# A change to a kernel

A Trainium2 kernel in Tile for eight cores. Each change is traced through the code before it is run; then its result is given, and at the end why.

## The inputs

From the reference program:

~~~python
kernel_name = 'mk_macaron_d1_jaxref_r4_e87e2b'
~~~

The reference program's inputs, by name, type and shape, before any split over the cores:

~~~text
L0_attn_x: bfloat16 [16, 512, 256]
L0_attn_Wq: bfloat16 [256, 1024]
L0_attn_bq: bfloat16 [1024]
L0_attn_Wkv: bfloat16 [256, 2048]
L0_attn_bkv: bfloat16 [2048]
L0_attn_Wo: bfloat16 [1024, 256]
L0_attn_bo: bfloat16 [256]
L0_ffn_slot_query: bfloat16 [1, 16, 256]
L0_ffn_d_Wq: bfloat16 [256, 256]
L0_ffn_d_Wk: bfloat16 [256, 256]
L0_ffn_d_Wv: bfloat16 [256, 256]
L0_ffn_d_Wo: bfloat16 [256, 256]
L0_ffn_d_bq: bfloat16 [256]
L0_ffn_d_bk: bfloat16 [256]
L0_ffn_d_bv: bfloat16 [256]
L0_ffn_d_bo: bfloat16 [256]
L0_ffn_c_Wq: bfloat16 [256, 256]
L0_ffn_c_Wk: bfloat16 [256, 256]
L0_ffn_c_Wv: bfloat16 [256, 256]
L0_ffn_c_Wo: bfloat16 [256, 256]
L0_ffn_c_bq: bfloat16 [256]
L0_ffn_c_bk: bfloat16 [256]
L0_ffn_c_bv: bfloat16 [256]
L0_ffn_c_bo: bfloat16 [256]
L0_ffn_e_ln_g: bfloat16 [16, 256]
L0_ffn_e_ln_b: bfloat16 [16, 256]
L0_ffn_e_W1: bfloat16 [16, 256, 1024]
L0_ffn_e_b1: bfloat16 [16, 1024]
L0_ffn_e_Wg: bfloat16 [16, 256, 1024]
L0_ffn_e_bg: bfloat16 [16, 1024]
L0_ffn_e_W2: bfloat16 [16, 1024, 256]
L0_ffn_e_b2: bfloat16 [16, 256]
~~~

## The kernel

This version passes the check below. Parts that the changes do not touch are left out, as marked.

~~~python
import contextlib
import numpy as np
import ml_dtypes
import concourse.bass as bass
from concourse import mybir
from concourse.replica_groups import get_cc_xor_peer_info
F32 = mybir.dt.float32
BF16 = mybir.dt.bfloat16
F16 = mybir.dt.float16
ACT = mybir.ActivationFunctionType
ALU = mybir.AluOpType
AX = mybir.AxisListType
GROUPS = [list(range(8))]
EXP_SET = "natural_log_exp_and_others"
ALL8 = ("core_a", "core_b", "hbm")
def input_shard_spec():
    spec = {"L0_attn_x": (ALL8, None, None)}
    for n, nd in (("ln_g", 2), ("ln_b", 2), ("W1", 3), ("b1", 2), ("Wg", 3), ("bg", 2), ("W2", 3), ("b2", 2)):
        spec["L0_ffn_e_" + n] = (ALL8,) + (None,) * (nd - 1)
    return spec
C_ID, C_NEG, C_BDM, C_SEL, C_FIRST = np.cumsum([0, 128, 128, 8, 16]).tolist()
C_BS, C_OBD, C_EX, C_CAUS, C_COS, C_SIN, C_END = np.cumsum([C_FIRST, 512, 128, 1024, 128, 512, 512]).tolist()
def _consts():
    p = np.arange(128)
    c = np.zeros((128, C_END), np.float32)
    c[:, C_ID:C_NEG] = np.eye(128)
    c[:, C_NEG:C_BDM] = -np.eye(128)
    c[:, C_BDM:C_SEL] = (p[:, None] // 16) == np.arange(8)[None, :]
    c[:, C_SEL:C_FIRST] = (p[:, None] % 16) == np.arange(16)[None, :]
    c[:, C_BS:C_OBD] = (p[:, None] == np.arange(512)[None, :] // 16) & (np.arange(512)[None, :] % 16 < 8)
    c[:, C_OBD:C_EX] = (p[:, None] // 16) == (p[None, :] // 16)
    c[:, C_CAUS:C_COS] = p[:, None] <= p[None, :]
    ang = (10000.0 ** (-2.0 * (p % 32) / 64.0))[:, None] * np.arange(512)[None, :]
    c[:, C_COS:C_SIN] = np.cos(ang)
    c[:, C_SIN:C_END] = np.where((p % 64) < 32, -1.0, 1.0)[:, None] * np.sin(ang)
    ex = c[:, C_EX:C_CAUS].reshape(128, 4, 2, 8, 16)
    for t in range(4):
        for i in range(2):
            for h in range(8):
                ex[t * 16 + 8 * i + h, t, i, h, :] = -1.0
    return c.astype(ml_dtypes.bfloat16)
class Bank:
    def __init__(self, tc):
        self.tc, self.first = tc, None
    def mm(self, out, lhsT, rhs, stop=False):
        nc = self.tc.nc
        i = nc.tensor.matmul(out, lhsT=lhsT, rhs=rhs, start=self.first is None, stop=stop, skip_group_check=True)
        if self.first is None:
            self.first = i
        else:
            self.tc.add_manual_dep(
                i.ins, self.first.ins.name,
                mybir.DependencyInfo(mybir.DependencyClass.NoSync, mybir.DependencyReason.DATA),
                reason="bank clear first",
            )
        return i
def kernel(tc, ins, outs):
    nc = tc.nc
    out = outs[0]
    I = {k[3:]: v.ap() if hasattr(v, "ap") and callable(v.ap) else v for k, v in ins.items()}
    consts_d = nc.inline_tensor(_consts(), name="consts")
    with tc.sbuf_pool(name="w", bufs=1) as W, tc.sbuf_pool(name="a", bufs=1) as A, \
            tc.sbuf_pool(name="tl", bufs=2) as TL, tc.sbuf_pool(name="t", bufs=1) as T, \
            tc.psum_pool(name="ps", bufs=2) as PS:
        def big():
            return PS.tile([128, 2, 512], F32, name="s", bufs=2)
        def otile():
            return PS.tile([128, 2, 512], F32, name="o", bufs=1)
        def gt(shape, dt=F32):
            return PS.tile(shape, dt, name="g", bufs=2)
        def bank():
            return Bank(tc)
        first = contextlib.ExitStack()
        HP = first.enter_context(tc.sbuf_pool(name="hp", bufs=1, reuse_waits="tile"))
        nc.scalar.preload_act_table_set(EXP_SET)
        x0 = [A.tile([128, 4, 256], BF16, name="x0_%d" % b) for b in range(2)]
        xd = I["attn_x"].rearrange("b (t p) d -> p b t d", p=128)
        cst = W.tile([128, C_END], BF16, name="cst")
        def load2(name, cols, eng, pool=W):
            t = pool.tile([128, 2, cols], BF16, name="w_" + name)
            eng.dma_start(out=t[:], in_=I[name].rearrange("(k p) n -> p k n", p=128))
            return t
        R_DQ, R_DV, R_DBO, R_N1 = 0, 2, 4, 6
        R_G, R_B, R_B2, R_CQ, R_CK, R_CV, R_BQ, R_BK, R_BV, R_N = (6 + np.cumsum([0, 4, 4, 4, 2, 2, 2, 8, 8, 8])).tolist()
        stg1 = A.tile([R_N1, 128], BF16, name="stg1")
        stg = A.tile([R_N - R_N1, 128], BF16, name="stg")
        cols = lambda nm: I[nm].rearrange("(r c) -> r c", c=128)
        ecols = lambda nm: I[nm].rearrange("e (r c) -> (e r) c", c=128)
        SY = nc.sync
        SY.dma_start(out=x0[0][:], in_=xd[:, 0])
        SY.dma_start(out=cst[:, 0:C_FIRST], in_=consts_d[:, 0:C_FIRST])
        dWk = load2("ffn_d_Wk", 256, SY, HP)
        slot = A.tile([16, 256], BF16, name="slot")
# ... lines 94 to 105 left out
        cWq = load2("ffn_c_Wq", 256, SY)
        eb = W.tile([32, 128], BF16, name="eb")
# ... lines 108 to 110 left out
        eW1 = W.tile([128, 2, 2, 1024], BF16, name="eW1")
        eWg = W.tile([128, 2, 2, 1024], BF16, name="eWg")
        eW2 = W.tile([128, 2, 8, 256], BF16, name="eW2")
        SY.dma_start(out=eW1[:], in_=I["ffn_e_W1"].rearrange("e (k p) f -> p e k f", p=128))
        SY.dma_start(out=eWg[:], in_=I["ffn_e_Wg"].rearrange("e (k p) f -> p e k f", p=128))
        cbo = A.tile([128, 256], BF16, name="cbo")
# ... lines 117 to 123 left out
        wqk = W.tile([128, 2, 2, 1024], BF16, name="wqk")
        SY.dma_start(out=wqk[:, 0], in_=I["attn_Wq"].rearrange("(k p) n -> p k n", p=128))
        SY.dma_start(out=wqk[:, 1], in_=wkv[:, :, 0:1024])
        aWv = W.tile([128, 2, 1024], BF16, name="aWv")
        SY.dma_start(out=aWv[:], in_=wkv[:, :, 1024:2048])
        aWo = W.tile([128, 8, 256], BF16, name="aWo")
        SY.dma_start(out=aWo[:], in_=I["attn_Wo"].rearrange("(k p) n -> p k n", p=128))
        abo = A.tile([1, 256], BF16, name="abo")
# ... lines 132 to 142 left out
        ident16 = W.tile([128, 128], F16, name="ident16")
        ident32 = W.tile([128, 128], F32, name="ident32")
        sel32 = W.tile([128, 16], F32, name="sel32")
# ... lines 146 to 148 left out
        epst = W.tile([128, 1], F32, name="epst")
        nc.vector.memset(epst[:], 1e-5)
        onet = W.tile([128, 1], F32, name="onet")
        nc.vector.memset(onet[:], 1.0)
        mean32 = W.tile([128, 128], F32, name="mean32")
        nc.vector.memset(mean32[:], 1.0 / 256.0)
        def split(pool, name, src, hp, eng=None, **kw):
            hi = pool.tile(list(src.shape), F16, name=name + "h", **kw)
            (eng or nc.vector.tensor_copy)(out=hi[:], in_=src)
            if not hp:
                return [hi]
            lo = pool.tile(list(src.shape), F16, name=name + "l", **kw)
            nc.vector.tensor_tensor(out=lo[:], in0=src, in1=hi[:], op=ALU.subtract)
            return [hi, lo]
        def terms(a, b):
            return [(x, y) for i, x in enumerate(a) for j, y in enumerate(b) if i + j < 2]
        def rstd_of(var_ap, n, name):
            ln = TL.tile([128, n], F32, name="ln" + name)
            p = var_ap.shape[0]
            nc.scalar.activation(out=ln[0:p], in_=var_ap, func=ACT.Ln, bias=epst[0:p, :])
            rs = TL.tile([128, n], F32, name="rs" + name)
            nc.scalar.activation(out=rs[0:p], in_=ln[0:p], func=ACT.Exp, scale=-0.5)
            return rs
        def layernorm_T(x, xnT, hp, pool=TL, ps=gt):
            dt = F32 if hp else xnT[0].dtype
            xn = pool.tile([128, 4, 256], dt, name="xn%d" % hp, bufs=1)
            def scale():
                st = TL.tile([128, 4, 6], F32, name="st")
                mv = TL.tile([128, 4, 2], F32, name="mv")
                for t in range(4):
                    nc.vector.bn_stats(out=st[:, t, :], in_=x[:, t, :])
                for t in range(4):
                    nc.vector.bn_aggr(out=mv[:, t, :], in_=st[:, t, :])
                rs = rstd_of(mv[:, :, 1], 4, "a")
                nb = TL.tile([128, 4], F32, name="nb")
                nc.vector.scalar_tensor_tensor(out=nb[:], in0=mv[:, :, 0], scalar=-1.0, in1=rs[:], op0=ALU.mult, op1=ALU.mult)
                for t in range(4):
                    if t % 2 == 0:
                        nc.scalar.activation(out=xn[:, t, :], in_=x[:, t, :], func=ACT.Identity,
                                             bias=nb[:, t:t + 1], scale=rs[:, t:t + 1])
                    else:
                        nc.vector.tensor_scalar(out=xn[:, t, :], in0=x[:, t, :], scalar1=rs[:, t:t + 1],
                                                scalar2=nb[:, t:t + 1], op0=ALU.mult, op1=ALU.add)
            def turn():
                idt = {F32: ident32, F16: ident16}.get(dt)
                idt = ident if idt is None else idt[:]
                if hp:
                    for k in range(2):
                        tp = ps([128, 512], F32)
                        for t in range(4):
                            nc.tensor.transpose(tp[:, t * 128:(t + 1) * 128], xn[:, t, k * 128:(k + 1) * 128], idt)
                        nc.scalar.copy(out=xnT[0][:, k, :], in_=tp[:])
                        nc.vector.tensor_tensor(out=xnT[1][:, k, :], in0=tp[:], in1=xnT[0][:, k, :], op=ALU.subtract)
                else:
                    for k, copy in enumerate((nc.vector.tensor_copy, nc.scalar.copy)):
                        tp = ps([128, 512], dt)
                        for t in range(4):
                            nc.tensor.transpose(tp[:, t * 128:(t + 1) * 128], xn[:, t, k * 128:(k + 1) * 128], idt)
                        copy(out=xnT[0][:, k, :], in_=tp[:])
            return [scale, turn]
        def exchange(dst, src):
            with tc.collective(replica_groups=GROUPS, shared_outs=[dst[:]], sems=1) as cc:
                (recv,) = cc.sems
                inc = cc.remote_dma_broadcast_einops(dst[:], src[:], remote_sem=recv, rearrange="R p S f -> S p R f")
                cc.wait_inc(recv, inc, acquire=[dst[:]])
        B2 = range(2)
        def first_attention(x, b, xnT, hp, pool, VdL, S, ps=gt):
            np_ = 2 if hp else 1
            dAp = dA[:np_]
            mx = T.tile([128, 2], F16, name="mx", bufs=2)
            PT = [(T, pool)[n].tile([128, 4, 256], F16, name="PT%d" % n, bufs=2) for n in range(np_)]
            U = T.tile([128, 2, 128], F32, name="U", bufs=2)
            attn = S["attn"] = T.tile([128, 2, 16], F32 if hp else F16, name="attn%d" % hp, bufs=2)
            def peak():
                for i in range(2):
                    sp = ps([128, 512])
                    for k in range(2):
                        nc.tensor.matmul(sp[:], lhsT=dA[0][:, k, i * 128:(i + 1) * 128], rhs=xnT[0][:, k, :],
                                         start=k == 0, stop=k == 1)
                    nc.vector.tensor_reduce(out=mx[:, i:i + 1], in_=sp[:], axis=AX.X, op=ALU.max)
# ... lines 229 to 243 left out
            def weigh():
                sb_ = big()
                for t2 in range(2):
# ... lines 247 to 257 left out
                    if hp:
                        P32 = pool.tile([128, 2, 256], F32, name="P32", bufs=2)
# ... lines 260 to 264 left out
            def mix():
                op = ps([128, 2, 129])
                rr = T.tile([128, 2], F32, name="rr", bufs=2)
# ... lines 268 to 281 left out
            def gather_heads():
                ap_ = ps([128, 2, 16])
                for i in range(2):
                    nc.tensor.matmul(ap_[:, i, :], lhsT=U[:, i, :], rhs=sel32[:], start=True, stop=True)
                for i in range(2):
                    nc.vector.tensor_scalar(out=attn[:, i, :], in0=ap_[:, i, :], scalar1=bias[:, R_DV + i:R_DV + i + 1],
                                            scalar2=None, op0=ALU.add)
            return layernorm_T(x, xnT, hp, pool, ps) + [peak, values, weigh, mix, gather_heads]
        def send_slots(S, hp, ps=gt):
            np_ = 2 if hp else 1
            attnT = split(T, "attnT", S["attn"][:], True) if hp else [S["attn"]]
            ops = ps([128, 2, 16])
            bk = bank()
            for k in range(2):
                for i in range(2):
                    for n in range(np_):
                        bk.mm(ops[:, k, :], dWo[:, i, k * 128:(k + 1) * 128], attnT[n][:, i, :], stop=i == 1 and n == np_ - 1)
            o_s = T.tile([128, 8, 4], F32, name="o_s", bufs=2)
            nc.vector.tensor_tensor(out=o_s[:].rearrange("p r (k e) -> p k r e", k=2),
                                    in0=ops[:].rearrange("p k (r e) -> p k r e", e=2),
                                    in1=dcT[:].rearrange("p r k e -> p k r e"), op=ALU.add)
            S["o_r"] = A.tile([128, 8, 4], F32, name="o_r", bufs=2)
            exchange(S["o_r"], o_s)
        def experts(S, hp, ps=gt):
# ... lines 306 to 308 left out
            def slot_norm():
                o_r = S["o_r"]
                orv = o_r[:].rearrange("p r (k e) -> p r k e", k=2)
                sq = T.tile([128, 8, 4], F32, name="sq")
# ... lines 313 to 319 left out
                m2 = T.tile([128, 16], F32, name="m2")
                var = T.tile([128, 16], F32, name="var")
                lnv = T.tile([128, 16], F32, name="lnv")
                rs = T.tile([128, 16], F32, name="rsx")
                cg = T.tile([128, 8, 4], F32, name="cg")
# ... lines 325 to 334 left out
                hT = tl["hT"] = T.tile([128, np_, 8, 2, 2], F16, name="hT%d" % hp)
                hp_ = [hT[:, n].rearrange("p r k e -> p (r k e)") for n in range(np_)]
                if hp:
                    h32 = T.tile([128, 8, 4], F32, name="h32")
# ... lines 339 to 344 left out
                obT = tl["obT"] = T.tile([128, 8, 4], F32, name="obT")
                nc.gpsimd.tensor_tensor(out=obT[:].rearrange("p r y -> p (r y)"), in0=o_r[:].rearrange("p r y -> p (r y)"),
                                        in1=flat(rep_["b2"]), op=ALU.add)
            def up():
                hT = tl["hT"]
                zp = tl["z"] = ps([128, 512 if hp else 256])
                zp = zp[:].rearrange("p (w e f n c) -> p w e f n c", w=2, e=2, f=8, n=np_)
                bk = bank()
                bk.mm(zp.rearrange("p w e f n c -> p (w e f) (n c)"), eb[:], bsel.rearrange("p (m c) -> p m c", c=16)[:, :, 0:8 * np_])
                for w, Wt in enumerate((eW1, eWg)):
                    for e in range(2):
                        for f in range(8):
                            for k in range(2):
                                bk.mm(zp[:, w, e, f], Wt[:, e, k, f * 128:(f + 1) * 128], hT[:, :, :, k, e], stop=k == 1)
            def silu():
                zp = tl["z"]
                if hp:
                    z = T.tile([128, 256], F32, name="z")
# ... lines 363 to 369 left out
                u = T.tile([128, 2, 128], F32, name="u")
                uf = u[:].rearrange("p w c -> p (w c)")
                nc.scalar.activation(out=uf, in_=zf, func=ACT.Exp, scale=-1.0)
                nc.scalar.activation(out=uf, in_=uf, func=ACT.Ln, bias=onet[:])
                nc.scalar.activation(out=uf, in_=uf, func=ACT.Exp, scale=-1.0)
                nc.vector.tensor_tensor(out=uf, in0=zf, in1=uf, op=ALU.mult)
                ug = tl["ug"] = T.tile([128, np_, 2, 8, 8], F16, name="ug%d" % hp)
                gf = [ug[:, n].rearrange("p e f c -> p (e f c)") for n in range(np_)]
                if hp:
                    ug32 = T.tile([128, 128], F32, name="ug32")
# ... lines 380 to 384 left out
            def down():
                ug = tl["ug"]
                yp = gt([128, 2, 2, np_, 8])
                bk = bank()
                for e in range(2):
                    for f in range(8):
                        for k in range(2):
                            bk.mm(yp[:, k, e], eW2[:, e, f, k * 128:(k + 1) * 128], ug[:, :, e, f, :], stop=f == 7)
                y_s = T.tile([128, 8, 4], F32, name="y_s", bufs=2)
                yo = y_s[:].rearrange("p r m -> p m r")
                yv = yp[:].rearrange("p k e n r -> p (k e) n r")
                for n in range(np_):
                    nc.vector.tensor_tensor(out=yo, in0=yv[:, :, n], in1=yo if n else tl["obT"][:].rearrange("p r m -> p m r"), op=ALU.add)
                S["y_r"] = A.tile([128, 8, 4], F32, name="y_r", bufs=2)
                exchange(S["y_r"], y_s)
            return [slot_norm, up, silu, down]
        def project_q(xnT, hp, S, ps=gt):
            np_ = 2 if hp else 1
            qT = S["qT"] = [A.tile([128, 2, 512], F16, name="qT%d" % n, bufs=2) for n in range(np_)]
            def run():
                for i in range(2):
                    qp = ps([128, 512])
                    for k in range(2):
                        for n in range(np_):
                            nc.tensor.matmul(qp[:], lhsT=cWq[:, k, i * 128:(i + 1) * 128], rhs=xnT[n][:, k, :],
                                             start=k == 0 and n == 0, stop=k == 1 and n == np_ - 1)
                    bq = bias[:, R_CQ + i:R_CQ + i + 1]
                    nc.scalar.activation(out=qT[0][:, i, :], in_=qp[:], func=ACT.Identity, bias=bq)
                    if hp:
                        nc.vector.scalar_tensor_tensor(out=qT[1][:, i, :], in0=qp[:], scalar=bq, in1=qT[0][:, i, :],
                                                       op0=ALU.add, op1=ALU.subtract)
            return run
        def second_attention(S, b, x, x_out, hp):
            np_ = 2 if hp else 1
            tl = {}
            def keys_values():
                yv = S["y_r"][:].rearrange("p r (k e) -> p k r e", k=2)
                oT = [T.tile([128, 2, 16], F16, name="oT%d" % n) for n in range(np_)]
                ov_ = [t[:].rearrange("p k (r e) -> p k r e", e=2) for t in oT]
                nc.vector.tensor_copy(out=ov_[0], in_=yv)
                if hp:
                    nc.vector.tensor_tensor(out=ov_[1], in0=yv, in1=ov_[0], op=ALU.subtract)
                kvp = gt([128, 2, 2, 16])
                bk = bank()
                for w, Wt in enumerate((cWk, cWv)):
                    for i in range(2):
                        for k in range(2):
                            for n in range(np_):
                                bk.mm(kvp[:, w, i, :], Wt[:, k, i * 128:(i + 1) * 128], oT[n][:, k, :], stop=k == 1 and n == np_ - 1)
                k32 = T.tile([128, 2, 16], F32 if hp else F16, name="k32_%d" % hp)
                v16 = T.tile([128, 2, 16], F16, name="v16")
                for w, r0, sc, dst in ((0, R_CK, 0.25, k32), (1, R_CV, 1.0, v16)):
                    for i in range(2):
                        nc.vector.tensor_scalar(out=dst[:, i, :], in0=kvp[:, w, i, :],
                                                scalar1=bias[:, r0 + i:r0 + i + 1], scalar2=sc, op0=ALU.add, op1=ALU.mult)
                kk = split(T, "kk", k32[:], True) if hp else [k32]
                def blocks(eng, nm, src):
                    t = T.tile([128, 2, 128], F16, name=nm)
                    eng.tensor_tensor(out=t[:].rearrange("p i (h s) -> p i h s", h=8),
                                      in0=src[:].unsqueeze(2).broadcast_to([128, 2, 8, 16]),
                                      in1=bdm.unsqueeze(1).unsqueeze(3).broadcast_to([128, 2, 8, 16]), op=ALU.mult)
                    return t
                tl["k"] = [blocks(nc.vector, "BDk%d" % n, kk[n]) for n in range(np_)]
                tl["v"] = blocks(nc.gpsimd, "BDv", v16)
            def row_max():
                s1 = big()
                s1v = s1[:].rearrange("p a (t c) -> p (a t) c", t=2)
                for t in range(4):
                    for i in range(2):
                        nc.tensor.matmul(s1v[:, t, i * 128:(i + 1) * 128],
                                         lhsT=S["qT"][0][:, i, t * 128:(t + 1) * 128], rhs=tl["k"][0][:, i, :],
                                         start=True, stop=True)
                    if t % 2 == 1:
                        a = t // 2
                        nc.vector.tensor_reduce(out=mx2[:, b, 32 * a:32 * a + 32],
                                                in_=s1[:, a].rearrange("p (n s) -> p n s", s=16), axis=AX.X, op=ALU.max)
            def max_T():
                mp = gt([128, 128], F16)
                nc.tensor.transpose(mp[:], mx2[:, b, :], ident16[:])
                mT = tl["mT"] = T.tile([128, 128], F16, name="mT")
                nc.vector.tensor_copy(out=mT[:], in_=mp[:])
                vop = gt([128, 2, 256])
                for i in range(2):
                    nc.tensor.matmul(vop[:, i, :], lhsT=tl["v"][:, i, :], rhs=cWo[:, i, :], start=True, stop=True)
                VO = tl["VO"] = T.tile([128, 2, 256], F16, name="VO")
                nc.vector.scalar_tensor_tensor(out=VO[:], in0=vop[:], scalar=0.5, in1=cbo[:].unsqueeze(1).broadcast_to([128, 2, 256]),
                                               op0=ALU.mult, op1=ALU.add)
            def probs():
                P = tl["P"] = T.tile([128, 2, 512], F16, name="PTc")
                s2 = big()
                for i in range(2):
                    bk = bank()
                    for bd_, q_ in terms(tl["k"], S["qT"]):
                        bk.mm(s2[:, i, :], bd_[:, i, :], q_[:, i, :])
                    for t in range(4):
                        bk.mm(s2[:, i, t * 128:(t + 1) * 128], expd[:, t, i, :], tl["mT"][:], stop=t == 3)
                    nc.scalar.activation(out=P[:, i, :], in_=s2[:, i, :], func=ACT.Exp)
            def normalise():
                P = tl["P"]
                lp = big()
                for i in range(2):
                    nc.tensor.matmul(lp[:, i, :], lhsT=onesBD, rhs=P[:, i, :], start=True, stop=True)
                    lnl = T.tile([128, 512], F32, name="lnl")
                    nc.scalar.activation(out=lnl[:], in_=lp[:, i, :], func=ACT.Ln)
                    rl = T.tile([128, 512], F16, name="rl", bufs=2)
                    nc.scalar.activation(out=rl[:], in_=lnl[:], func=ACT.Exp, scale=-1.0)
                    nc.vector.tensor_tensor(out=P[:, i], in0=P[:, i], in1=rl[:], op=ALU.mult)
            def finish():
                xp = big()
                for t2 in range(2):
                    bk = bank()
                    for i in range(2):
                        for tt in range(2):
                            t = 2 * t2 + tt
                            bk.mm(xp[:, t2, tt * 256:(tt + 1) * 256], tl["P"][:, i, t * 128:(t + 1) * 128], tl["VO"][:, i, :],
                                  stop=i == 1)
                    sl = slice(2 * t2, 2 * t2 + 2)
                    nc.vector.tensor_tensor(out=x_out[:, sl, :], in0=xp[:, t2, :].rearrange("p (t d) -> p t d", t=2),
                                            in1=x[:, sl, :], op=ALU.add)
            return [keys_values, row_max, max_T, probs, normalise, finish]
        def alt(shape, dt=F32):
            t = big()
            n = int(np.prod(shape[1:]))
            v = t[:].rearrange("p a c -> p (a c)")
            if dt != F32:
                v = v.bitcast(dt)
            v = v[:, 0:n]
            return v if len(shape) == 2 else v.rearrange("p (a c) -> p a c", a=shape[1])
        x1 = [A.tile([128, 4, 256], F32, name="x1_%d" % b) for b in B2]
        S1 = [{}, {}]
# ... lines 515 to 517 left out
        slotT = HP.tile([128, 2, 16], BF16, name="slotT")
# ... lines 519 to 523 left out
        dWkT = HP.tile([128, 2, 256], BF16, name="dWkT")
        nc.vector.tensor_copy(out=dWkT[:], in_=wps[:])
        bias = W.tile([128, R_N], F32, name="bias")
# ... lines 527 to 529 left out
        qps = gt([128, 2, 16])
# ... lines 531 to 534 left out
        qT16 = HP.tile([128, 2, 16], F32, name="qT16")
# ... lines 536 to 538 left out
        BDq = HP.tile([128, 2, 128], F32, name="BDq")
# ... lines 540 to 547 left out
        for k in range(2):
            for i in range(2):
                for n, part in enumerate(BDq2):
                    bk.mm(aps[:, k, i * 128:(i + 1) * 128], dWkT[:, i, k * 128:(k + 1) * 128], part[:, i, :], stop=n == 1)
        dA = split(W, "dA", aps[:], True)
        Vd = [W.tile([128, 4, 2, 129], F16, name="Vd%d" % b) for b in B2]
        VdL = [HP.tile([128, 4, 2, 128], F16, name="VdL%d" % b) for b in B2]
        for b in B2:
            nc.gpsimd.memset(Vd[b][:, :, :, 128:129].rearrange("p t i o -> p (t i o)"), 1.0)
        dcT = W.tile([128, 8, 2, 2], F32, name="dcT")
        for k in range(2):
            nc.gpsimd.tensor_scalar(
                out=dcT[:, :, k], in0=slotT[:, k, :].rearrange("p (r e) -> p r e", e=2),
                scalar1=bias[:, R_DBO + k:R_DBO + k + 1], scalar2=None, op0=ALU.add)
        bps = gt([128, R_N - R_N1], BF16)
        nc.tensor.transpose(bps[:], stg[:], ident[0:R_N - R_N1, 0:R_N - R_N1])
        nc.vector.tensor_copy(out=bias[:, R_N1:R_N], in_=bps[:])
        rep_ = {}
        for nm, r0 in (("g", R_G), ("b", R_B), ("b2", R_B2)):
            rep_[nm] = W.tile([128, 8, 2, 2], F32, name="rep" + nm)
            for k in range(2):
                nc.gpsimd.tensor_copy(out=rep_[nm][:, :, k],
                                      in_=bias[:, r0 + k:r0 + 4:2].unsqueeze(1).broadcast_to([128, 8, 2]))
        mx2 = W.tile([128, 2, 128], F16, name="mx2")
        nc.gpsimd.memset(mx2[:], 0.0)
        nc.gpsimd.tensor_scalar(out=cbo[:], in0=cbo[:], scalar1=1.0 / 32.0, scalar2=None, op0=ALU.mult)
        xnT = [[A.tile([128, 2, 512], F16, name="xnT%d" % n, bufs=2) for n in range(2)] for b in B2]
        d0 = first_attention(x0[0], 0, xnT[0], True, HP, VdL[0], S1[0])
        d1 = first_attention(x0[1], 1, xnT[1], True, HP, VdL[1], S1[1], alt)
        e0, e1 = (experts(S1[b], True, ps) for b, ps in enumerate((gt, alt)))
        c0, c1 = (second_attention(S1[b], b, x0[b], x1[b], True) for b in B2)
        q0 = project_q(xnT[0], True, S1[0])
        q1 = project_q(xnT[1], True, S1[1], alt)
        s0 = lambda: send_slots(S1[0], True)
        s1 = lambda: send_slots(S1[1], True, alt)
        def warm(k, src):
            wp = otile()
            for _ in range(k):
                nc.tensor.matmul(wp[:, 0, :], lhsT=ident, rhs=src, start=True, stop=True)
        def run(fs, src):
            for f in fs:
                if isinstance(f, int):
                    warm(f, src)
                else:
                    f()
        THREE = {mybir.EngineType.PE, mybir.EngineType.DVE, mybir.EngineType.Activation}
        d0[0]()
        d0[1]()
        with tc.manual_schedule(engines=THREE):
            run((d0[2], d1[0], d0[3], d0[4], d1[1], d0[5], d0[6], q0, s0, d1[2], d1[3], e0[0], d1[4], e0[1], e0[2], d1[5],
                 e0[3], d1[6], s1, 2), eW1[:, 0, 0, 0:512])
        xn1T = [A.tile([128, 2, 512], BF16, name="xn1T%d" % b) for b in B2]
        n0, n1 = (layernorm_T(x1[b], [xn1T[b]], False) for b in B2)
        with tc.manual_schedule(engines=THREE):
            run((c0[0], 3, c0[1], 2, c0[2], c0[3], e1[0], c0[4], e1[1], c0[5], n0[0], 4, n0[1]),
                eW1[:, 0, 0, 0:512])
        first.close()
        x2 = [A.tile([128, 4, 256], F32, name="x2_%d" % b) for b in B2]
        Rall = [A.tile([128, 8, 2, 4], F32, name="Rall%d" % b) for b in B2]
        xn2T = [[A.tile([128, 2, 512], F16, name="xnT0", bufs=2)] for b in B2]
        x3 = [A.tile([128, 4, 256], BF16, name="x0_%d" % b) for b in B2]
        S2 = [{}, {}]
        OFF = [0, 512, 896, 1152, 1280]
        def qk_project(b, c, w, qk):
            pp = gt([128, 512])
            for k in range(2):
                nc.tensor.matmul(pp[:], lhsT=wqk[:, w, k, bass.ds(128 * c, 128)], rhs=xn1T[b][:, k, :], start=k == 0, stop=k == 1)
            nc.scalar.activation(out=qk[:, w, :], in_=pp[:], func=ACT.Identity, bias=bias[:, bass.ds((R_BQ, R_BK)[w] + c, 1)])
        def swap_halves(qs, qk):
            for h in range(4):
                g = h ^ 1
                nc.sync.dma_start(out=qs[32 * h:32 * h + 32], in_=qk[32 * g:32 * g + 32])
        def rotate(qr, qk, qs):
            nc.vector.tensor_tensor(out=qk[:], in0=qk[:], in1=cosT.unsqueeze(1).broadcast_to([128, 2, 512]), op=ALU.mult)
            nc.vector.tensor_tensor(out=qs[:], in0=qs[:], in1=sinT.unsqueeze(1).broadcast_to([128, 2, 512]), op=ALU.mult)
            nc.vector.tensor_tensor(out=qr[:], in0=qk[:], in1=qs[:], op=ALU.add)
        def v_project(Va, b, t, hf):
            vp = gt([128, 512])
            for k in range(2):
                nc.tensor.matmul(vp[:], lhsT=xn1T[b][:, k, t * 128:(t + 1) * 128],
                                 rhs=aWv[:, k, 512 * hf:512 * hf + 512], start=k == 0, stop=k == 1)
            nc.vector.tensor_copy(out=Va[:, t, 8 * hf:8 * hf + 8, 0:64], in_=vp[:].rearrange("p (h d) -> p h d", h=8))
        def to_OT(dst, c, Os):
            tp = gt([128, 512], BF16)
            for i in range(4):
                nc.tensor.transpose(tp[:, i * 128:(i + 1) * 128], Os[:, i].rearrange("p h d -> p (h d)"), ident)
            nc.vector.tensor_scalar(out=dst, in0=tp[:], scalar1=bias[:, bass.ds(R_BV + c, 1)], scalar2=None, op0=ALU.add)
        def out_begin(OT, cs):
            xp = big()
            bks = [bank(), bank()]
            for t in range(4):
                bks[t // 2].mm(xp[:, t // 2, (t % 2) * 256:(t % 2) * 256 + 256], causal[0:1, :], abo[:])
            out_more(OT, cs, xp, bks)
            return xp, bks
        def out_more(OT, cs, xp, bks):
            for t in range(4):
                for c in cs:
                    bks[t // 2].mm(xp[:, t // 2, (t % 2) * 256:(t % 2) * 256 + 256], OT[:, c, t * 128:(t + 1) * 128], aWo[:, c, :],
                                   stop=c == 7)
        def out_end(b, xp):
            for t2 in range(2):
                sl = slice(2 * t2, 2 * t2 + 2)
                nc.vector.tensor_tensor(out=x2[b][:, sl, :], in0=xp[:, t2, :].rearrange("p (t d) -> p t d", t=2),
                                        in1=x1[b][:, sl, :], op=ALU.add)
        def count_safe(b):
            R_ = Rall[b][:].rearrange("p c h i -> p (c h i)")
            hi_ok = TL.tile([128, 64], F32, name="hi_ok", bufs=1)
            nc.vector.tensor_scalar(out=hi_ok[:], in0=R_, scalar1=1e25, scalar2=None, op0=ALU.is_le)
            ok = TL.tile([128, 64], F32, name="ok", bufs=1)
            nc.vector.scalar_tensor_tensor(out=ok[:], in0=R_, scalar=1e-25, in1=hi_ok[:], op0=ALU.is_ge, op1=ALU.mult)
            okc = TL.tile([128, 2], F32, name="okc", bufs=1)
# ... lines 659 to 662 left out
            oki = TL.tile([1, 1], mybir.dt.int32, name="oki", bufs=2)
            nc.vector.tensor_copy(out=oki[:], in_=okp[0:1, :])
            return oki
        def with_max(b, oki, OT):
            n_ok = nc.values_load(oki[0:1, 0:1], min_val=0, max_val=128)
            with tc.If(n_ok < 128, preferred_fallthrough_block=False):
                with tc.sbuf_pool(name="tb%d" % b, bufs=1) as TB:
                    Vb = TB.tile([128, 4, 128], BF16, name="Vb")
                    qk = TB.tile([128, 2, 512], BF16, name="qkb")
                    qs = TB.tile([128, 2, 512], BF16, name="qsb")
                    qr = TB.tile([128, 2, 512], BF16, name="qrb")
                    Os = TB.tile([128, 4, 2, 64], BF16, name="Osb")
                    with tc.For_i(0, 8, 1) as c:
                        vp = gt([128, 512])
                        for t in range(4):
                            for k in range(2):
                                nc.tensor.matmul(vp[:, t * 128:(t + 1) * 128], lhsT=xn1T[b][:, k, t * 128:(t + 1) * 128],
                                                 rhs=aWv[:, k, bass.ds(128 * c, 128)], start=k == 0, stop=k == 1)
                        nc.vector.tensor_copy(out=Vb[:].rearrange("p t d -> p (t d)"), in_=vp[:])
                        for w in range(2):
                            qk_project(b, c, w, qk)
                        swap_halves(qs, qk)
                        rotate(qr, qk, qs)
                        for i in range(4):
                            for hh in range(2):
                                hs = slice(64 * hh, 64 * hh + 64)
                                sp = gt([128, 512])
                                nc.tensor.matmul(sp[:], lhsT=qr[hs, 0, i * 128:(i + 1) * 128], rhs=qr[hs, 1, :], start=True, stop=True)
                                sm = TB.tile([128, 512], F32, name="sm")
                                nc.vector.tensor_copy(out=sm[:], in_=sp[:])
                                nc.gpsimd.affine_select(out=sm[:], in_=sm[:], pattern=[[-1, 512]], compare_op=ALU.is_ge,
                                                        fill=-3.0e38, base=128 * i, channel_multiplier=1)
                                nm = TB.tile([128, 1], F32, name="nm")
                                nc.vector.tensor_reduce(out=nm[:], in_=sm[:], axis=AX.X, op=ALU.max)
                                nc.vector.tensor_scalar(out=sm[:], in0=sm[:], scalar1=nm[:], scalar2=None, op0=ALU.subtract)
                                ls = TB.tile([128, 1], F32, name="ls")
                                nc.scalar.activation(out=sm[:], in_=sm[:], func=ACT.Exp, scale=0.125, accum_out=ls[:])
                                lr = TB.tile([128, 1], F32, name="lr")
                                nc.vector.reciprocal(out=lr[:], in_=ls[:])
                                pn = TB.tile([128, 512], BF16, name="pn")
                                nc.vector.tensor_scalar(out=pn[:], in0=sm[:], scalar1=lr[:], scalar2=None, op0=ALU.mult)
                                tp = gt([128, 512], BF16)
                                for j in range(i + 1):
                                    nc.tensor.transpose(tp[:, j * 128:(j + 1) * 128], pn[:, j * 128:(j + 1) * 128], ident)
                                pt = TB.tile([128, 512], BF16, name="pt")
                                nc.vector.tensor_copy(out=pt[:, 0:128 * (i + 1)], in_=tp[:, 0:128 * (i + 1)])
                                op = gt([128, 64])
                                for j in range(i + 1):
                                    nc.tensor.matmul(op[:], lhsT=pt[:, j * 128:(j + 1) * 128], rhs=Vb[:, j, 64 * hh:64 * hh + 64],
                                                     start=j == 0, stop=j == i)
                                nc.vector.tensor_copy(out=Os[:, i, hh, :], in_=op[:])
                        to_OT(OT[:, bass.ds(c, 1), :].rearrange("p o t -> p (o t)"), c, Os)
                    xp, _ = out_begin(OT, range(8))
                    out_end(b, xp)
        od = out.rearrange("(r b) (t p) d -> b r p t d", b=2, p=128)
        pieces = ((0, 2), (2, 4))
        def gather(b, every):
            with tc.collective(replica_groups=GROUPS, shared_outs=[every[:]], sems=len(pieces), stream="gather",
                               alternate_barrier_sems=True) as cc:
                for (t0, t1), sem in zip(pieces, cc.sems):
                    dst = every[:, :, t0 * 256:t1 * 256]
                    for arm in tc.SwitchCoreId([mybir.EngineType.Pool], n=128):
                        me = arm.logical % 8
                        if me == 0:
                            if t0 == 0:
                                cc.wait_entry_barrier(synchronizes=[every[:]])
                            total = sum(bin(get_cc_xor_peer_info(arm.logical + r, r).peer_dma_mask).count("1") for r in range(1, 8))
                            cc.wait_inc(sem, total, acquire=[dst])
                        else:
                            to = get_cc_xor_peer_info(arm.logical, me)
                            cc.remote_dma(dst[:, me, :], x3[b][:, t0:t1, :].rearrange("p t d -> p (t d)"), remote_sem=sem,
                                          pid=to.peer_pid, routing_id=to.peer_routing_id, dma_engine_mask=to.peer_dma_mask)
        def store(b, every):
            ev = every[:].rearrange("p r (t d) -> p r t d", d=256)
            for t0, t1 in pieces:
                nc.sync.dma_start(out=od[b, 0, :, t0:t1], in_=x3[b][:, t0:t1, :])
                for t in range(t0, t1):
                    nc.sync.dma_start(out=od[b, 1:8, :, t].rearrange("r p d -> p r d"), in_=ev[:, 1:8, t])
        def clear(every):
            for r in range(8):
                nc.gpsimd.memset(every[:, r, :], 0.0)
        with tc.sbuf_pool(name="ta", bufs=2, reuse_waits="tile") as TA:
            Va = [TA.tile([128, 4, 16, 65], BF16, name="Va%d" % b, bufs=1) for b in B2]
            OTs = {}
            U_ = [(b, c) for b in range(2) for c in range(8)]
            st = {}
            def proj(u, w):
                if u < 16:
                    if w == 0:
                        st["qk", u] = TA.tile([128, 2, 512], BF16, name="qk", bufs=4)
                    qk_project(*U_[u], w, st["qk", u])
                    if w == 1:
                        st["qs", u] = TA.tile([128, 2, 512], BF16, name="qs", bufs=3)
                        swap_halves(st["qs", u], st["qk", u])
            def rot(u):
                if u < 16:
                    st["qr", u] = TA.tile([128, 2, 512], BF16, name="qr", bufs=3)
                    rotate(st["qr", u], st.pop(("qk", u)), st.pop(("qs", u)))
            def scores(u, js):
                if u >= 16:
                    return
                if js[0] == 0:
                    st["P", u] = TA.tile([128, 2, 1280], BF16, name="P")
# ... lines 766 to 775 left out
            def mask(u, j):
                if u < 16:
                    step = OFF[j + 1] - OFF[j]
                    if OFF[j] + 2 * step <= 1280:
                        v = st["P", u][:, :, OFF[j]:OFF[j] + 2 * step].rearrange("p h (a c) -> p h a c", a=2)[:, :, :, 0:128]
                        nc.gpsimd.tensor_tensor(out=v, in0=v, in1=causal.unsqueeze(1).unsqueeze(1).broadcast_to([128, 2, 2, 128]),
                                                op=ALU.mult)
                    else:
                        for jj in (j, j + 1):
                            v = st["P", u][:, :, OFF[jj]:OFF[jj] + 128]
                            nc.gpsimd.tensor_tensor(out=v, in0=v, in1=causal.unsqueeze(1).broadcast_to([128, 2, 128]), op=ALU.mult)
            def pv(u, i0, i1):
# ... lines 788 to 799 left out
                if i1 == 4:
                    ov = op[:, :, 0:260].rearrange("p h (i c) -> p h i c", c=65)
                    nc.vector.reciprocal(out=Rall[b][:, c], in_=ov[:, :, :, 64])
                    Os = st["Os", u] = TA.tile([128, 4, 2, 64], BF16, name="Os")
                    nc.vector.tensor_tensor(out=Os[:].rearrange("p i h d -> p h i d"), in0=ov[:, :, :, 0:64],
                                            in1=Rall[b][:, c].unsqueeze(3).broadcast_to([128, 2, 4, 64]), op=ALU.mult)
            def tr(u):
                if 0 <= u < 16:
                    b, c = U_[u]
                    if c == 0:
                        OTs[b] = TA.tile([128, 8, 512], BF16, name="OT", bufs=1)
# ... lines 811 to 819 left out
            vs = [(b, t, hf) for b in B2 for hf in range(2) for t in range(4)]
            def vstep(k=1):
                for _ in range(k):
                    if vs:
                        v_project(Va[vs[0][0]], *vs.pop(0))
            aside = []
            def side(k=1):
                for _ in range(k):
                    if aside:
                        f = aside.pop(0)
                        if f:
                            f()
            def step(n):
                scores(n, (0,))
                proj(n + 3, 0)
                rot(n + 2)
                side()
                scores(n, (1,))
                mask(n, 0)
                pv(n - 1, 0, 2)
                proj(n + 3, 1)
                side()
                scores(n, (2, 3))
                mask(n, 2)
                pv(n - 1, 2, 4)
                tr(n - 2)
                if n == 9:
                    st["oki"] = count_safe(0)
                side()
                vstep(2 if n < 2 else 0 if n < 5 else 1 if n < 7 else 2)
            for b in B2:
                nc.vector.memset(Va[b][:, :, :, 64:65].rearrange("p t i o -> p (t i o)"), 1.0)
            with tc.manual_schedule(engines=THREE):
                proj(0, 0)
                proj(0, 1)
                proj(1, 0)
                proj(1, 1)
                proj(2, 0)
                proj(2, 1)
                e1[2]()
                vstep(2)
                e1[3]()
                vstep(1)
                rot(0)
                vstep(1)
                rot(1)
            aside += [q1, c1[0], None, c1[1], None, c1[2], c1[3], None, c1[4], None, c1[5], n1[0], None, None, n1[1]]
            with tc.manual_schedule(engines={mybir.EngineType.PE}):
                for n in range(10):
                    step(n)
            assert not aside
            with_max(0, st["oki"], OTs[0])
            d = first_attention(x2[0], 0, xn2T[0], False, TL, None, S2[0])
            e = experts(S2[0], False)
            c0 = second_attention(S2[0], 0, x2[0], x3[0], False)
            aside += [d[0], None, d[1], project_q(xn2T[0], False, S2[0]), d[2], d[3], d[4], None, d[5], None, d[6],
                      lambda: send_slots(S2[0], False), None, None, e[0], None, e[1], e[2], None, e[3], None, None, c0[0]]
            with tc.manual_schedule(engines={mybir.EngineType.PE}):
                for n in range(10, 18):
                    step(n)
                assert not aside
            oki = count_safe(1)
            with_max(1, oki, OTs[1])
        with tc.sbuf_pool(name="ev", bufs=1, reuse_waits="tile") as EV:
            every = [EV.tile([128, 8, 1024], BF16, name="every%d" % b) for b in B2]
            for ev in every:
                clear(ev)
            d = first_attention(x2[1], 1, xn2T[1], False, TL, None, S2[1], alt)
            with tc.manual_schedule(engines={mybir.EngineType.PE}):
                d[0]()
                c0[1]()
                c0[2]()
                d[1]()
                c0[3]()
                d[2]()
                c0[4]()
                d[3]()
                d[4]()
                c0[5]()
                gather(0, every[0])
                d[5]()
                d[6]()
                send_slots(S2[1], False)
                store(0, every[0])
                project_q(xn2T[1], False, S2[1])()
                for f in experts(S2[1], False) + second_attention(S2[1], 1, x2[1], x3[1], False):
                    f()
            gather(1, every[1])
            store(1, every[1])
~~~

## The check

Each version is built for the chip and then run in the instruction-level simulator with its race detector on. The run must end, and the outputs must be finite and agree with the reference within bounds. A version can fail by a data race, a semaphore race, a deadlock, NaN or inf, wrong values, a read of memory that it has not written, or a refusal by the build. The simulator fills memory that was never written with NaN and refuses most reads of bytes that still belong to an earlier tile. Tile gives a tile its slot at its first write; tiles of one tag take their slots in the order in which the code first writes them, while other ready work may be reordered; a deadlock over slots is found when the kernel is built.

## Change 1, to the kernel above

~~~diff
--- before.py
+++ after.py
@@ -58,6 +58,7 @@
     nc = tc.nc
     out = outs[0]
     I = {k[3:]: v.ap() if hasattr(v, "ap") and callable(v.ap) else v for k, v in ins.items()}
+    zeros_d = nc.inline_tensor(np.zeros((128, 1024), ml_dtypes.bfloat16), name="zeros")
     consts_d = nc.inline_tensor(_consts(), name="consts")
     with tc.sbuf_pool(name="w", bufs=1) as W, tc.sbuf_pool(name="a", bufs=1) as A, \
             tc.sbuf_pool(name="tl", bufs=2) as TL, tc.sbuf_pool(name="t", bufs=1) as T, \
@@ -401,19 +402,23 @@
         def project_q(xnT, hp, S, ps=gt):
             np_ = 2 if hp else 1
             qT = S["qT"] = [A.tile([128, 2, 512], F16, name="qT%d" % n, bufs=2) for n in range(np_)]
-            def run():
+            qps = []
+            def mm():
                 for i in range(2):
                     qp = ps([128, 512])
+                    qps.append(qp)
                     for k in range(2):
                         for n in range(np_):
                             nc.tensor.matmul(qp[:], lhsT=cWq[:, k, i * 128:(i + 1) * 128], rhs=xnT[n][:, k, :],
                                              start=k == 0 and n == 0, stop=k == 1 and n == np_ - 1)
+            def add():
+                for i, qp in enumerate(qps):
                     bq = bias[:, R_CQ + i:R_CQ + i + 1]
                     nc.scalar.activation(out=qT[0][:, i, :], in_=qp[:], func=ACT.Identity, bias=bq)
                     if hp:
                         nc.vector.scalar_tensor_tensor(out=qT[1][:, i, :], in0=qp[:], scalar=bq, in1=qT[0][:, i, :],
                                                        op0=ALU.add, op1=ALU.subtract)
-            return run
+            return mm, add
         def second_attention(S, b, x, x_out, hp):
             np_ = 2 if hp else 1
             tl = {}
@@ -594,12 +599,12 @@
         d0[0]()
         d0[1]()
         with tc.manual_schedule(engines=THREE):
-            run((d0[2], d1[0], d0[3], d0[4], d1[1], d0[5], d0[6], q0, s0, d1[2], d1[3], e0[0], d1[4], e0[1], e0[2], d1[5],
+            run((d0[2], d1[0], d0[3], d0[4], d1[1], d0[5], d0[6], *q0, s0, d1[2], d1[3], e0[0], d1[4], e0[1], e0[2], d1[5],
                  e0[3], d1[6], s1, 2), eW1[:, 0, 0, 0:512])
         xn1T = [A.tile([128, 2, 512], BF16, name="xn1T%d" % b) for b in B2]
         n0, n1 = (layernorm_T(x1[b], [xn1T[b]], False) for b in B2)
         with tc.manual_schedule(engines=THREE):
-            run((c0[0], 3, c0[1], 2, c0[2], c0[3], e1[0], c0[4], e1[1], c0[5], n0[0], 4, n0[1]),
+            run((c0[0], 3, c0[1], 2, c0[2], c0[3], e1[0], c0[4], e1[1], c0[5], n0[0], q1[0], n0[1]),
                 eW1[:, 0, 0, 0:512])
         first.close()
         x2 = [A.tile([128, 4, 256], F32, name="x2_%d" % b) for b in B2]
@@ -738,9 +743,6 @@
                 nc.sync.dma_start(out=od[b, 0, :, t0:t1], in_=x3[b][:, t0:t1, :])
                 for t in range(t0, t1):
                     nc.sync.dma_start(out=od[b, 1:8, :, t].rearrange("r p d -> p r d"), in_=ev[:, 1:8, t])
-        def clear(every):
-            for r in range(8):
-                nc.gpsimd.memset(every[:, r, :], 0.0)
         with tc.sbuf_pool(name="ta", bufs=2, reuse_waits="tile") as TA:
             Va = [TA.tile([128, 4, 16, 65], BF16, name="Va%d" % b, bufs=1) for b in B2]
             OTs = {}
@@ -852,28 +854,26 @@
             with tc.manual_schedule(engines=THREE):
                 proj(0, 0)
                 proj(0, 1)
+                e1[2]()
+                q1[1]()
                 proj(1, 0)
                 proj(1, 1)
                 proj(2, 0)
                 proj(2, 1)
-                e1[2]()
                 vstep(2)
                 e1[3]()
-                vstep(1)
                 rot(0)
-                vstep(1)
+                vstep(2)
                 rot(1)
-            aside += [q1, c1[0], None, c1[1], None, c1[2], c1[3], None, c1[4], None, c1[5], n1[0], None, None, n1[1]]
+            aside += [c1[0], None, None, c1[1], None, c1[2], c1[3], None, c1[4], None, c1[5], n1[0], None, None, n1[1]]
             with tc.manual_schedule(engines={mybir.EngineType.PE}):
                 for n in range(10):
                     step(n)
             assert not aside
             with_max(0, st["oki"], OTs[0])
             d = first_attention(x2[0], 0, xn2T[0], False, TL, None, S2[0])
-            e = experts(S2[0], False)
-            c0 = second_attention(S2[0], 0, x2[0], x3[0], False)
-            aside += [d[0], None, d[1], project_q(xn2T[0], False, S2[0]), d[2], d[3], d[4], None, d[5], None, d[6],
-                      lambda: send_slots(S2[0], False), None, None, e[0], None, e[1], e[2], None, e[3], None, None, c0[0]]
+            aside += [d[0], None, None, None, d[1], None, d[2], None, d[3], d[4], None, None, d[5], None, None, d[6], None,
+                      lambda: send_slots(S2[0], False)]
             with tc.manual_schedule(engines={mybir.EngineType.PE}):
                 for n in range(10, 18):
                     step(n)
@@ -883,26 +883,15 @@
         with tc.sbuf_pool(name="ev", bufs=1, reuse_waits="tile") as EV:
             every = [EV.tile([128, 8, 1024], BF16, name="every%d" % b) for b in B2]
             for ev in every:
-                clear(ev)
+                nc.sync.dma_start(out=ev[:], in_=zeros_d[:, :].unsqueeze(1).broadcast_to([128, 8, 1024]))
             d = first_attention(x2[1], 1, xn2T[1], False, TL, None, S2[1], alt)
+            e0, e1 = (experts(S2[b], False) for b in B2)
+            q0, q1 = (project_q(xn2T[b], False, S2[b]) for b in B2)
+            c0, c1 = (second_attention(S2[b], b, x2[b], x3[b], False) for b in B2)
             with tc.manual_schedule(engines={mybir.EngineType.PE}):
-                d[0]()
-                c0[1]()
-                c0[2]()
-                d[1]()
-                c0[3]()
-                d[2]()
-                c0[4]()
-                d[3]()
-                d[4]()
-                c0[5]()
-                gather(0, every[0])
-                d[5]()
-                d[6]()
-                send_slots(S2[1], False)
-                store(0, every[0])
-                project_q(xn2T[1], False, S2[1])()
-                for f in experts(S2[1], False) + second_attention(S2[1], 1, x2[1], x3[1], False):
+                for f in (d[0], e0[0], d[1], e0[1], d[2], e0[2], d[3], e0[3], d[4], *q0, d[5], c0[0], d[6],
+                          lambda: send_slots(S2[1], False), c0[1], *q1, c0[2], c0[3], e1[0], c0[4], e1[1], e1[2], c0[5],
+                          lambda: gather(0, every[0]), lambda: store(0, every[0]), e1[3], *c1):
                     f()
             gather(1, every[1])
             store(1, every[1])
~~~

### Trace

1. Hunks in order.
 - `zeros_d`: a new DRAM constant of zeros, [128, 1024] bf16.
 - `project_q` now returns `mm, add`. `mm` writes two tiles through `ps` and keeps both in `qps`; `add` reads them into `qT`.
 - First block: `*q0` in place of `q0`. Tag "g".
 - Second block: `q1[0]` replaces the warm-up count 4, between `n0[0]` and `n0[1]`. `q1` uses `alt`, so tag "s".
 - `clear` is removed.
 - Third block: `e1[2]` and `q1[1]` move up, after `proj(0, 1)`; the vsteps are regrouped.
 - First aside list loses `q1`. The second loses the project, expert and second-attention parts of batch 0.
 - EV: each `every` is filled by a DMA from `zeros_d`; the tail is reordered into one loop.

2. PSUM budget. `big()` is [128, 2, 512] F32 = 4 KiB = two banks, two buffers: four banks. `otile()` takes two banks, `gt` two of one bank. All eight are used, so no third "s" slot exists. `alt` calls `big()` on every call, so each `alt` tile takes a whole "s" slot, whatever its shape.

3. `q0` with `gt`. `mm` first-writes two "g" tiles and holds both. `add` follows at once in the list, with no further `gt` between. ACT reads qp0 and qp1, DVE reads them as well, and both slots then free for `s0`, whose `ops = ps([128, 2, 16])` waits on those readers. The readers need only matmuls already issued. No cycle in this place.

4. `q1[0]` with `alt`. Which "s" tiles are live when PE reaches it? The second block runs `c0[3], e1[0], c0[4], e1[1], c0[5], n0[0], q1[0], n0[1]`. `c0[3]` is probs (`s2`), `c0[4]` is normalise (`lp`). `e1` was built with `alt`, since `enumerate` over `(gt, alt)` gives b = 1 the second. So `e1[1]`, which is `up`, runs `zp = tl["z"] = ps([128, 512 if hp else 256])` and takes an "s" slot. `c0[5]`, finish, takes the next one for `xp`.

5. Slots by hand. Call the slot of `lp` A and the other B, B being freed once probs' Exp has read `s2`. `zp` goes to B. `xp` goes to A after `lp`'s two Ln reads. Next in the tag is qp0: A frees when finish's two adds into `x_out` have read `xp`; those adds depend on matmuls already issued, so qp0 gets A. Next is qp1: A is now held by qp0, whose readers are in `q1[1]`; B is held by `zp`, whose readers are in `silu`, `e1[2]`. Both readers are in the third block.

6. Does anything read `zp` for the last time before `e1[2]`? `silu` opens with `zp = tl["z"]`, and its lines 363 to 369 are left out, but they are inside `silu`. No printed line copies `zp` earlier: `up` only writes it. So qp1's first matmul must wait for instructions of `e1[2]` or `q1[1]`.

7. Can these run with PE held at qp1? Both blocks are `tc.manual_schedule(engines=THREE)`, with PE, DVE and Activation in code order. On PE, after qp1 come the transposes of `n0[1]` and then `proj(0, 0)`. `n0[1]` is `turn` with `hp` False: `for k, copy in enumerate((nc.vector.tensor_copy, nc.scalar.copy))`, reading `tp` that PE transposes. So DVE has a copy, and ACT has a copy, that each need a PE instruction behind qp1. In code order both copies come before `silu`.

8. ACT is held: `qk_project` of `proj(0, 0)` and `proj(0, 1)` ends in `nc.scalar.activation(out=qk[:, w, :], in_=pp[:], ...)`, and its matmuls are also behind qp1 on PE. These come before `e1[2]` in the same third block.

9. The cycle: qp1's matmul (PE) waits for slot B; slot B waits for `silu` (DVE and ACT); on ACT `silu` stands behind the activations of `proj(0, 0)` and `proj(0, 1)` in its own block; their matmuls read `xn1T[0]`, which the `n0[1]` copies write; the copies wait for transposes that stand behind qp1 on PE. Slot A gives no way out, since `q1[1]` is later than `e1[2]`. The Trainium skill states that MATMULs start and complete in program order and that ScalarE and VectorE are strict FIFO, so a queue built in this order cannot step around it.

10. Is there an escape? It would need the scheduler to lift a third-block DVE reader of `zp` over the second block's `n0[1]` copy. The blocks are separate, and the engine that reads `zp` is in the omitted lines; if it were DVE alone and blocks were not ordered with each other, qp1 could be freed. The printed code gives no such freedom inside a block. This is the one remaining doubt.

11. How did the earlier version avoid it? In place of `q1[0]` stood `4`, a warm-up through `otile()`, tag "o". It took no "s" slot, and `zp` could wait in B until `e1[2]`. The old `q1` ran from `aside` after `silu`, with write and read of each tile together.

12. `every` and the zero DMA. The source AP [128, 8, 1024] repeats by a zero step; a DMA source may repeat. Destination names each element once: 128 × 8 × 1024. Source and destination are both bf16, so sync may issue it with no cast. `gather` declares `shared_outs=[every[:]]`, and its `tc.collective` opens after the zero write in the code. It closes there.

13. Tail. `e0` and `e1` use `gt`: `e0[1]` holds one "g" until `e0[2]`, with only `d[2]` (on `alt`) between. `*q0` takes both "g" after `e0[3]` has written and read its own `yp`; `d[4]` is on `big()`. `*q1` and `*c1` are likewise consecutive. `e1[1], e1[2]` are adjacent. `obT` has one buffer: `e0[3]` reads it before `e1[0]` writes. `S2[0]["o_r"]` is made by the send lambda at the end of the second aside list, before `e0[0]`. The aside list has 18 entries and eight steps of three `side()` calls pop up to 24, so the assert holds. The first list has 15 entries against 30 pops.

14. Weighing. No race or stale read was found in the tail. The "s" slot cycle at qp1 holds on every schedule that keeps code order, and a slot deadlock is found at the build, ahead of any run. The forecast is a deadlock, with the reordering of step 10 as the doubt.

Verdict before the run: it deadlocks (chance of passing: 10 in 100).

### Result

The version deadlocked.

~~~text
concourse.bass_interp.DeadlockException: Deadlock detected!
Tile s_988 (needed by I-989, InstMatmult from kernel.py::412) is waiting for a slot of tag 's' (without tag= or offset=, a tile's tag is its name) of pool 'ps' (bufs=2); all of that tag's slots are held by s_886, s_983.
If the tiles on a line above must be live at the same time, raise bufs= for their tag or give some of them another tag.
Core 0, ins I-990, InstMatmult from kernel.py::412 deadlocked waiting for instruction I-989, InstMatmult from kernel.py::412 to start in instruction I-990
Core 0, ins I-991, InstMatmult from kernel.py::412 deadlocked waiting for instruction I-990, InstMatmult from kernel.py::412 to start in instruction I-991
Core 0, ins I-994, InstMatmult from kernel.py::207 deadlocked waiting for instruction I-992, InstMatmult from kernel.py::412 to start in instruction I-994
Core 0, ins I-995, InstMatmult from kernel.py::207 deadlocked waiting for instruction I-994, InstMatmult from kernel.py::207 to start in instruction I-995
Core 0, ins I-996, InstMatmult from kernel.py::207 deadlocked waiting for instruction I-995, InstMatmult from kernel.py::207 to start in instruction I-996
Core 0, ins I-997, InstMatmult from kernel.py::207 deadlocked waiting for instruction I-994, InstMatmult from kernels/tile_own_3
~~~

## Trying a fix

Step 5 found this, and step 9 its cycle: the waiting s_988 is qp1, s_983 is qp0 and s_886 is zp. Both qp halves fill 4 KiB, exactly one "s" slot, so one shared tile leaves q1[0] in its early place.

~~~diff
--- before.py
+++ after.py
@@ -405,6 +405,7 @@
             qps = []
             def mm():
-                for i in range(2):
-                    qp = ps([128, 512])
+                pair = None if ps is gt else ps([128, 2, 512])
+                for i in range(2):
+                    qp = ps([128, 512]) if pair is None else pair[:, i, :]
                     qps.append(qp)
                     for k in range(2):
~~~

The pair takes the slot that finish's adds free, while zp keeps the other until silu; up to q1[1] no printed line asks for a third. Each half has its own bank, so start=True clears nothing of the other, and PSUM stays at eight banks. The "g" callers keep two one-bank tiles. The remaining risk is a later fault that the build never reached: the reordered tail, or the zero DMA ahead of gather's barrier. Chance of passing: 82 in 100.

The patched version passed the check.

The pass confirms that one `s` slot for both halves of `q1[0]` breaks the cycle, and that the reordered tail and the zero DMA pass with it; neither was tested alone, and the patched version was not run on a chip. The patch cures the fault and keeps the change whole. It gives up the separate release of the two halves: the slot frees only after the last read of both. No other printed place needs mending.

## Why change 1 failed

The deciding rule, slots by tag and first write in code order, comes from the message and from the section on the check. `zp` never frees its slot, because `silu`, which holds its readers, stands on ACT behind the activations of `proj(0, 0)` and `proj(0, 1)`, whose matmuls read `xn1T[0]` and so need the `n0[1]` transposes queued on PE behind the waiting write of qp1. A reader that comes later in the code but needs nothing behind that write would still have run and freed the slot.

Before the change, the count `4` stood in this place and took the `o` slot. `q1` ran from `aside`, after `silu` had read `zp`, and in the code the reads of each of its tiles stood before the write of the next.

On a chip. The build stops while the instructions are being ordered, so no program exists and nothing reaches a chip.

The trace in hindsight. Steps 5, 7, 8 and 9 decide the case and hold. Step 5 counted the tiles through two slots, step 7 named the transposes that stand behind the second projection tile, step 8 named the activations that come before `e1[2]` in the same block, and step 9 closed the cycle.

Step 6 rested partly on left-out lines of `silu`, and said so. The result settles the doubt of step 10: the order was not relaxed enough to free `zp`. Which reader in `silu` was held is not printed. The closings of steps 12 and 13 concern lines that the patched version keeps, and its pass agrees with them.

To carry over. When a function is split into a PSUM write and a later read, list every tile of its tag first written before that read, and check that the reads which free the slots it needs do not depend, through data or through the fixed order of their own engines, on an instruction that is queued behind its first write.
